# A change to a kernel

A Trainium2 kernel in raw Bass. Each change is traced through the code before it is run; then its result is given, and at the end why.

## The inputs

From the reference program:

~~~python
kernel_name = 'mk_metaformer_d1_conv_nchw256_42d1e8'
~~~

The reference program's inputs, by name, type and shape:

~~~text
x: float32 [4, 256, 64, 64]
L0_conv_wq: float32 [64, 256]
L0_conv_bq: float32 [64]
L0_conv_wk: float32 [64, 256]
L0_conv_bk: float32 [64]
L0_conv_wv: float32 [256, 256]
L0_conv_bv: float32 [256]
L0_ffn_attention_mask: float32 [8, 1, 1, 4096]
L0_ffn_wr: float32 [256, 1]
L0_ffn_br: float32 [1]
L0_ffn_w1: float32 [256, 1024]
L0_ffn_b1: float32 [1024]
L0_ffn_w2: float32 [1024, 256]
L0_ffn_b2: float32 [256]
~~~

## The kernel

This version passes the check below. Parts that the changes do not touch are left out, as marked.

~~~python
from contextlib import ExitStack
import concourse.bass as bass
from concourse import mybir
F32 = mybir.dt.float32
F16 = mybir.dt.float16
I32 = mybir.dt.int32
U32 = mybir.dt.uint32
ALU = mybir.AluOpType
ACT = mybir.ActivationFunctionType
AX = mybir.AxisListType
P = 128
B = 4
N = 4096
C = 256
D = 64
HID = 1024
CC = C // P
HC = HID // P
NT = N // P
KEEP = N // 2
QB = 256
QT = QB // P
NB = N // QB
BLOCKS = B * NB
AHEAD = NB + 1
STEPS = NT // 2
UNITS = QT * (N // 512)
VW = 514
VLO = 258
ROWS = B * KEEP
FB = 256
FT = FB // P
NF = ROWS // FB
RING = 4
NI = NF // RING
SHIFT = 6.0
UNIT_OF = [1, 2, 1, 1, 1, 2, 1, 1, 2, 1, 1, 1, 1, 0, 0, 0]
assert sum(UNIT_OF) == UNITS and len(UNIT_OF) == STEPS
BIG = 100000.0
def build(nc, x, wq, wk, wv, bq, bk, bv, wr, br, w1, b1, w2, b2, out):
    ctx = ExitStack()
    with ctx:
        def sb(name, shape, dt):
            return ctx.enter_context(nc.sbuf_tensor(name, shape, dt))
        def sem(name):
            return ctx.enter_context(nc.semaphore(name))
        packed = nc.dram_tensor("packed", (ROWS, 2), F32, kind="Internal").ap()
        ln_rows = nc.dram_tensor("ln_rows", (B * N, C), F32, kind="Internal").ap()
        x_v = x.rearrange("(k t p) c -> k p t c", p=P, t=QT)
# ... lines 50 to 55 left out
        wq_s = sb("wq_s", [P, 2, CC, P], F16)
        wk_s = sb("wk_s", [P, 2, CC, P], F16)
        wv_s = sb("wv_s", [P, 2, CC, C], F16)
        w1_s = sb("w1_s", [P, 2, CC, HID], F16)
        w2_s = sb("w2_s", [P, 2, HC, C], F16)
        bq_s = sb("bq_s", [P, 1], F32)
        bk_s = sb("bk_s", [P, 1], F32)
        br_s = sb("br_s", [P, 1], F32)
        b1_s = sb("b1_s", [P, HC], F32)
        bv_s = sb("bv_s", [P, QT, C], F32)
        wr_s = sb("wr_s", [P, C], F32)
        b2_s = sb("b2_s", [P, FT, C], F32)
        ka = [sb(f"ka{i}", [P, N], F16) for i in range(2)]
        kb = [sb(f"kb{i}", [P, N], F16) for i in range(2)]
        qa = [sb(f"qa{i}", [P, N], F16) for i in range(2)]
        qb = [sb(f"qb{i}", [P, N], F16) for i in range(2)]
        vs = [sb(f"vs{i}", [P, NT, VW], F16) for i in range(2)]
        xp = sb("xp", [P, QT, C], F32)
        xr = sb("xr", [P, QT, C], F32)
        y32 = sb("y32", [P, QT, C], F32)
        yhl = sb("yhl", [P, 2, QT, C], F16)
        yt = sb("yt", [P, 2, CC, QB], F16)
        st = sb("st", [P, QT, 6], F32)
        mv = sb("mv", [P, QT, 2], F32)
        ve = sb("ve", [P, QT], F32)
        rstd = sb("rstd", [P, QT], F32)
        mhalf = sb("mhalf", [P, QT], F32)
        p32 = sb("p32", [P, 2, 2, QB], F32)
# ... lines 84 to 90 left out
        tb = sb("tb", [P, QT, C], F32)
# ... lines 92 to 96 left out
        wjunk = sb("wjunk", [P, QT, C], F32)
        lnb = sb("lnb", [P, QT, C], F32)
        res = sb("res", [P, QT, C], F32)
# ... lines 100 to 137 left out
        h32, hhi, hlo = p32, phi, plo
        yb = tb
        zb = sb("zb", [P, 2, FT, C], F32)
        stage = vs[1][:, :, :].rearrange("p a b -> p (a b)").bitcast(F32)
        sizes = [CC * P, CC * P, CC * C, CC * HID, HC * C]
        starts = [sum(sizes[:i]) for i in range(len(sizes))]
        staged = [stage[:, a:a + n] for a, n in zip(starts, sizes)]
        split = [w[:, :, :, :].rearrange("p h a b -> p h (a b)") for w in (wq_s, wk_s, wv_s, w1_s, w2_s)]
        bank = [ctx.enter_context(nc.psum_tensor(f"bank{i}", [P, 512], F32)) for i in range(8)]
        s_bank = [bank[0], bank[1]]
        m_bank = [bank[2], bank[3]]
        o_bank = [bank[4], bank[5]]
        r_bank = bank[6]
        p_bank = bank[7]
        h_bank = [bank[0], bank[1]]
        y_bank = [bank[2], bank[3]]
        x_bank = bank[4]
        def f16(b):
            return b[:, :].bitcast(F16)
        weights_in = sem("weights_in")
        xp_in = sem("xp_in")
        xr_in = sem("xr_in")
        consts = sem("consts")
        waits_settled = sem("waits_settled")
        consts_dve = sem("consts_dve")
        w_hi = sem("w_hi")
        w_lo = sem("w_lo")
        var_ready = sem("var_ready")
        dve_p = sem("dve_p")
        rstd_ready = sem("rstd_ready")
        y_ready = sem("y_ready")
        yhi_ready = sem("yhi_ready")
        ylo_ready = sem("ylo_ready")
        t_done = sem("t_done")
        yt_ready = sem("yt_ready")
        kq_done = sem("kq_done")
        kqhi_ready = sem("kqhi_ready")
        kqlo_ready = sem("kqlo_ready")
        v_done = sem("v_done")
        vhi_ready = sem("vhi_ready")
        vlo_ready = sem("vlo_ready")
# ... lines 179 to 218 left out
        E_N = 9
        P_N = 2 * QT
        own_order = [0]
        ROUTE_PARTS = 11
        ROUTE_AT = {0: 0, 2: 1, 4: 2, 6: 3, 8: 4, 10: 5}
        RC_N = 10
        WEIGHTS = 14 * 16
        CONSTS_DVE = 10
        def settled(eng):
            eng.sem_inc(waits_settled, 1)
        block = ctx.enter_context(nc.Block())
        @block.sync
        def _(sp):
            for k, w in enumerate((wq, wk, wv, w1, w2)):
                sp.dma_start(staged[k], w).then_inc(weights_in, 16)
            for s, w in ((bq_s, bq), (bk_s, bk), (br_s, br), (b1_s, b1), (wr_s, wr)):
                sp.dma_start(s[:, :], w).then_inc(weights_in, 16)
            for s, w in ((bv_s, bv), (b2_s, b2)):
                for i in range(2):
                    sp.dma_start(s[:, i, :], w).then_inc(weights_in, 16)
            def of_block(view, k):
                return view[bass.ds(k, 1)].rearrange("k p t c -> p (k t) c")
            def load_projected(h):
                sp.wait_ge(y_ready, h * QT + QT)
                sp.dma_start(xp[:, :, :], of_block(x_v, h)).then_inc(xp_in, 16)
            def load_residual(k):
                sp.wait_ge(dve_e, k * E_N + 3)
                sp.dma_start(xr[:, :, :], of_block(x_v, k)).then_inc(xr_in, 16)
            def store_ln(k):
                sp.wait_ge(ln_ready, k * QT + QT)
                sp.dma_start(of_block(ln_v, k), lnb[:, :, :]).then_inc(ln_out, 16)
            def store_sum(k):
                sp.wait_ge(res_ready, k + 2)
                sp.dma_start(of_block(out_v, k), res[:, :, :]).then_inc(res_out, 16)
            with sp.Fori(0, AHEAD + 1) as h:
                load_projected(h)
            load_residual(0)
            load_projected(AHEAD + 1)
            with sp.Fori(1, BLOCKS - AHEAD - 1) as k:
                load_residual(k)
                load_projected(k + AHEAD + 1)
                store_ln(k - 1)
                store_sum(k - 1)
            with sp.Fori(BLOCKS - AHEAD - 1, BLOCKS) as k:
                load_residual(k)
                store_ln(k - 1)
                store_sum(k - 1)
            store_ln(BLOCKS - 1)
            store_sum(BLOCKS - 1)
            sp.wait_ge(pack_out, (B - 1) * NT * 16)
            def load_ids(f, ring):
                sp.dma_start(idw[:, ring, :, :],
                             packed_v[bass.ds(f, 1)].rearrange("f p t c -> p (f t) c")).then_inc(id_in[ring], 16)
            def load_ids_of(i):
                for ring in range(RING):
                    sp.wait_ge(z_out[ring], i * (FT * 16))
                    load_ids(i * RING + ring, ring)
            for ring in range(RING):
                load_ids(ring, ring)
            with sp.Fori(1, NI - NI // B) as i:
                load_ids_of(i)
            sp.wait_ge(pack_out, B * NT * 16)
            with sp.Fori(NI - NI // B, NI) as i:
                load_ids_of(i)
            sp.wait_ge(ln_out, BLOCKS * 16 + 16)
            sp.wait_ge(res_out, BLOCKS * 16 + 16)
            for ring in range(RING):
                sp.wait_ge(z_out[ring], NI * FT * 16)
        @block.gpsimd
        def _(pool):
            G = nc.gpsimd
# ... lines 290 to 292 left out
            G.iota(cand_i[:, :], pattern=[[1, 15]], base=1, channel_multiplier=0).then_inc(consts, 1)
            pool.wait_ge(consts, 4)
            G.affine_select(out=ident[:, :], in_=ident[:, :], compare_op=ALU.not_equal, fill=1.0,
                            base=0, pattern=[[-1, P]], channel_multiplier=1).then_inc(consts, 1)
            G.affine_select(out=tri16[:, :], in_=tri16[:, :], compare_op=ALU.is_ge, fill=1.0,
                            base=0, pattern=[[-1, P]], channel_multiplier=1).then_inc(consts, 1)
            def project_rstd(h):
                pool.wait_ge(var_ready, h + 1)
                G.tensor_tensor(rstd[:, :], ve[:, :], mhalf[:, :], ALU.pow).then_inc(rstd_ready, 1)
            def project_lo(h):
                pool.wait_ge(yhi_ready, h + 1)
                pool.wait_ge(t_done, h + 1)
                G.tensor_tensor(yhl[:, 1, :, :], y32[:, :, :], yhl[:, 0, :, :], ALU.subtract).then_inc(ylo_ready, 1)
            def end_rstd(k):
                pool.wait_ge(evar_ready, k + 1)
                G.tensor_tensor(erstd[:, :], eve[:, :], mhalf[:, :], ALU.pow).then_inc(erstd_ready, 1)
            def residual(k):
                pool.wait_ge(xr_in, k * 16 + 16)
                G.tensor_tensor(xr[:, :, :], xr[:, :, :], bv_s[:, :, :], ALU.add).then_inc(xr_ready, 1)
            def end_sum(k):
                pool.wait_ge(ln_ready, k * QT + QT)
                pool.wait_ge(res_out, k * 16 + 16)
                G.tensor_tensor(res[:, :, :], tb[:, :, :], lnb[:, :, :], ALU.add).then_inc(res_ready, 1)
            def pack(tiles):
                for t in tiles:
                    G.indirect_dma_start(
                        out=packed, out_offset=bass.IndirectOffsetOnAxis(ap=rowi[:, t:t + 1].bitcast(U32), axis=0),
                        in_=pk[:, t, :], in_offset=None, bounds_check=ROWS - 1, oob_is_err=False,
                    ).then_inc(pack_out, 16)
            def attend(k, first, projects):
                if projects:
                    project_rstd(k + AHEAD)
                if not first:
                    end_rstd(k - 1)
                residual(k)
                if projects:
                    project_lo(k + AHEAD)
                if not first:
                    end_sum(k - 1)
            pool.wait_ge(weights_in, WEIGHTS)
            pool.wait_ge(consts_dve, CONSTS_DVE)
            project_rstd(0)
            project_lo(0)
            with pool.Fori(1, AHEAD) as h:
                project_rstd(h)
                project_lo(h)
            attend(0, True, True)
            with pool.Fori(1, NB) as k:
                attend(k, False, True)
            for b in range(1, B):
                for nb in range(3):
                    attend(b * NB + nb, False, b < B - 1)
                pool.wait_ge(rows_ready, b)
                for nb in range(3, 11):
                    pack(range((nb - 3) * 4, (nb - 2) * 4))
                    attend(b * NB + nb, False, b < B - 1)
                pool.wait_ge(pack_out, b * NT * 16)
                with pool.Fori(11, NB - 1) as nb:
                    attend(b * NB + nb, False, b < B - 1)
# ... lines 352 to 354 left out
            def gather(f, i, ring):
                pool.wait_ge(id_in[ring], i * 16 + 16)
                if not (isinstance(f, int) and f < 2):
                    pool.wait_ge(tlo_ready, f - 1)
                    settled(pool)
                for t in range(FT):
# ... lines 361 to 365 left out
            def scatter(f, ring):
                pool.wait_ge(z_ready, f * FT + FT)
                settled(pool)
                for t in range(FT):
# ... lines 370 to 373 left out
                    ).then_inc(z_out[ring], 16)
            pool.wait_ge(ln_out, BLOCKS * 16 + 16)
            pool.wait_ge(res_out, BLOCKS * 16 + 16)
            def mlp(i, packs, last):
                for ring in range(RING):
# ... lines 379 to 385 left out
            mlp(0, None, False)
            pool.wait_ge(rows_ready, B)
            for i in range(1, 5):
                mlp(i, (i - 1) * 8, False)
# ... lines 390 to 392 left out
        @block.scalar
        def _(act):
            A = nc.scalar
            act.wait_ge(weights_in, WEIGHTS)
            for s, w in zip(staged, split):
                A.copy(w[:, 0, :], s).then_inc(w_hi, 1)
            def y_hi(h):
                act.wait_ge(y_ready, h * QT + QT + 2)
                act.wait_ge(t_done, h + 1)
                A.copy(yhl[:, 0, :, :], y32[:, :, :]).then_inc(yhi_ready, 1)
            def y_t(h):
                act.wait_ge(t_done, h + 2)
                A.copy(yt[:, :, :, :].rearrange("p h c n -> p (h c n)"), f16(p_bank)).then_inc(yt_ready, 1)
            def kq_hi(h, par, nb):
                cols = bass.ds(nb * QB, QB)
                act.wait_ge(kq_done, h + 1)
                A.activation(ka[par][:, cols], p_bank[:, 0:QB], ACT.Identity, bias=bk_s[:, 0:1])
                A.activation(qb[par][:, cols], p_bank[:, QB:2 * QB], ACT.Identity, bias=bq_s[:, 0:1])
                A.activation(qa[par][0:D, cols], p_bank[0:D, QB:2 * QB], ACT.Identity, bias=bq_s[0:D, 0:1]
                             ).then_inc(kqhi_ready, 1)
            def v_hi(h, par, nb):
                act.wait_ge(v_done, h + 1)
                A.copy(vs[par][:, bass.ds(nb * QT, QT), 0:C], p_bank[:, :].rearrange("p (t c) -> p t c", t=QT)
                       ).then_inc(vhi_ready, 1)
            def exponent(t, j):
                act.wait_ge(s_done, t + 1)
                act.wait_ge(lo_done, t + 1)
                A.activation(p32[:, j % 2, :, :].rearrange("p m n -> p (m n)"), s_bank[j % 2][:, :], ACT.Exp
                             ).then_inc(exp_done, 1)
            def p_hi(t, j):
                act.wait_ge(exp_done, t + 3)
                act.wait_ge(pv_done, t + 1)
                A.copy(phi[:, j % 4, :, :], p32[:, j % 2, :, :]).then_inc(hi_done, 1)
            def evacuate(k):
                act.wait_ge(pv_done, k * STEPS + STEPS + 4)
                for i in range(QT):
                    last = A.copy(oe[:, i, :], o_bank[i][:, 0:C + 1])
                last.then_inc(o_read, 1)
            def row(k, par, nb):
                act.wait_ge(row_done, k + 1)
                A.copy(qb[par][D:D + 1, bass.ds(nb * QB, QB)], r_bank[D:D + 1, 0:QB]).then_inc(row_ready, 1)
            def attend(k, following, projected, first=False):
                for j in range(STEPS):
                    t = k * STEPS + j
                    p_hi(t, j)
                    if j + 1 < STEPS or following:
                        exponent(t + 1, (j + 1) % STEPS)
                    if j == 0 and not first:
                        evacuate(k - 1)
                    if j == 13 and following:
                        row(k + 1, *following)
                    if projected:
                        if j == 5:
                            y_hi(k + AHEAD)
                        elif j == 9:
                            y_t(k + AHEAD)
                        elif j == 11:
                            kq_hi(k + AHEAD, *projected)
                        elif j == 14:
                            v_hi(k + AHEAD, *projected)
            y_hi(0)
            y_t(0)
            with act.Fori(0, NB) as h:
                y_hi(h + 1)
                kq_hi(h, 0, h)
                v_hi(h, 0, h)
                y_t(h + 1)
            kq_hi(NB, 1, 0)
            v_hi(NB, 1, 0)
            row(0, 0, 0)
            exponent(0, 0)
            for b in range(B):
# ... lines 465 to 471 left out
            def row_hi(f, ring, i):
                act.wait_ge(f_in[ring], (i + 1) * (FT * 16))
                act.wait_ge(ft_done, f + 1)
                A.copy(thl[:, 0, :, :], rowb[:, ring % 2, :, :]).then_inc(thi_ready, 1)
            def mlp(f, ring, i, last):
                for p in range(HC // 2):
                    q = f * (HC // 2) + p
                    act.wait_ge(h_done, q + 1)
                    act.wait_ge(hlo_ready, q + 1)
                    A.activation(h32[:, p % 2, 0, :], h_bank[p % 2][:, 0:FB], ACT.Gelu_apprx_tanh,
                                 bias=b1_s[:, 2 * p:2 * p + 1])
                    A.activation(h32[:, p % 2, 1, :], h_bank[p % 2][:, FB:2 * FB], ACT.Gelu_apprx_tanh,
                                 bias=b1_s[:, 2 * p + 1:2 * p + 2]).then_inc(gelu_done, 1)
                    act.wait_ge(gelu_done, q + 3)
                    act.wait_ge(w2_done, q + 1)
# ... lines 487 to 496 left out
        def _(dve):
            V = nc.vector
            for s, n in ((y_ready, 2), (ylo_ready, 1), (t_done, 1), (vlo_ready, 1), (exp_done, 2), (lo_done, 2),
# ... lines 500 to 502 left out
                dve.sem_inc(s, n)
            V.memset(ones16[:, :], 1.0).then_inc(consts_dve, 1)
            V.memset(mhalf[:, :], -0.5).then_inc(consts_dve, 1)
            V.memset(zeros[:, :], 0.0).then_inc(consts_dve, 1)
            V.memset(rbase[:, :], 0.0).then_inc(consts_dve, 1)
            dve.wait_ge(consts, 6)
            V.tensor_copy(cand1[:, :], cand_i[:, :]).then_inc(consts_dve, 1)
            V.tensor_copy(tokf[:, :], tok[:, :]).then_inc(consts_dve, 1)
            for n, (s, w) in enumerate(zip(staged, split)):
                dve.wait_ge(w_hi, n + 1)
                V.tensor_tensor(w[:, 1, :], s, w[:, 0, :], ALU.subtract).then_inc(w_lo, 1)
            dve.wait_ge(w_lo, 5)
            for i in range(2):
                V.memset(vs[i][:, :, C:C + 1], 1.0).then_inc(consts_dve, 1)
                V.memset(kb[i][D:D + 1, :], 1.0).then_inc(consts_dve, 1)
            def variance(h):
                dve.wait_ge(xp_in, h * 16 + 16)
                for t in range(QT):
                    V.bn_stats(st[:, t, :], xp[:, t, :]).then_inc(dve_p, 1)
            def var_eps(h):
                dve.wait_ge(dve_p, h * P_N + QT)
                settled(dve)
                for t in range(QT):
                    V.bn_aggr(mv[:, t, :], st[:, t, :]).then_inc(dve_p, 1)
                dve.wait_ge(dve_p, h * P_N + 2 * QT)
                V.tensor_scalar(ve[:, :], mv[:, :, 1], 1e-6, None, ALU.add).then_inc(var_ready, 1)
            def normalise(h):
                dve.wait_ge(rstd_ready, h + 1)
                dve.wait_ge(ylo_ready, h + 1)
                for t in range(QT):
                    V.tensor_scalar(y32[:, t, :], xp[:, t, :], mv[:, t, 0:1], rstd[:, t:t + 1],
                                    ALU.subtract, ALU.mult).then_inc(y_ready, 1)
            def kq_lo(h, par, nb):
                cols = bass.ds(nb * QB, QB)
                dve.wait_ge(kqhi_ready, h + 1)
                V.scalar_tensor_tensor(out=kb[par][0:D, cols], in0=p_bank[0:D, 0:QB], scalar=bk_s[0:D, 0:1],
                                       in1=ka[par][0:D, cols], op0=ALU.add, op1=ALU.subtract)
                V.scalar_tensor_tensor(out=qa[par][D:2 * D, cols], in0=p_bank[D:2 * D, QB:2 * QB],
                                       scalar=bq_s[D:2 * D, 0:1], in1=qb[par][D:2 * D, cols],
                                       op0=ALU.add, op1=ALU.subtract).then_inc(kqlo_ready, 1)
            def v_lo(h, par, nb):
                dve.wait_ge(vhi_ready, h + 1)
                tiles = bass.ds(nb * QT, QT)
                V.tensor_tensor(vs[par][:, tiles, VLO:VLO + C], p_bank[:, :].rearrange("p (t c) -> p t c", t=QT),
                                vs[par][:, tiles, 0:C], ALU.subtract).then_inc(vlo_ready, 1)
            def p_lo(t, j):
                dve.wait_ge(hi_done, t + 1)
                V.tensor_tensor(plo[:, j % 4, :, :], p32[:, j % 2, :, :], phi[:, j % 4, :, :],
                                ALU.subtract).then_inc(lo_done, 1)
            def unit_max(k, u):
                dve.wait_ge(m_done, k * UNITS + u + 1)
                V.tensor_reduce(mpart[:, u // 8, u % 8:u % 8 + 1], m_bank[u % 2][:, :], AX.X, ALU.max
                                ).then_inc(m_read, 1)
            def row_max(k):
                dve.wait_ge(m_read, k * UNITS + UNITS + 2)
                V.tensor_reduce(mrow[:, :], mpart[:, :, :], AX.X, ALU.max).then_inc(dve_m, 1)
                dve.wait_ge(dve_m, k + 1)
                V.tensor_scalar(negm[:, :], mrow[:, :], -1.0, SHIFT, ALU.mult, ALU.add).then_inc(negm_ready, 1)
            def end_block(k, nb, part):
                e0 = k * E_N + E_N
# ... lines 563 to 599 left out
            PART_AT = {1: 0, 2: 1, 4: 2, 5: 3, 6: 4, 7: 5, 8: 6}
            def attend(k, following, projected, ended, routed=None):
                u = 0
                for j in range(STEPS):
                    p_lo(k * STEPS + j, j)
                    if following:
                        for _ in range(UNIT_OF[j]):
                            unit_max(k + 1, u)
                            u += 1
                        if UNIT_OF[j] and u == UNITS:
                            row_max(k + 1)
                    if j in PART_AT and ended is not None:
                        end_block(k - 1, ended, PART_AT[j])
                    if projected:
                        if j == 0:
                            variance(k + AHEAD)
                        elif j == 3:
                            var_eps(k + AHEAD)
                        elif j == 4:
                            normalise(k + AHEAD)
                        elif j == 12:
                            kq_lo(k + AHEAD, *projected)
                        elif j == 15:
                            v_lo(k + AHEAD, *projected)
                    if routed and j in ROUTE_AT and routed[1] + ROUTE_AT[j] < ROUTE_PARTS:
                        route(routed[0], routed[1] + ROUTE_AT[j])
            def route(b, part):
                def own(ins):
                    ins.then_inc(dve_r, 1)
                    own_order[0] += 1
                    dve.wait_ge(dve_r, own_order[0])
# ... lines 631 to 641 left out
                def rank_of(col_sums, prefix):
                    own(V.tensor_tensor_scan(csum[:, :], zeros[:, :], col_sums, 0.0, ALU.add, ALU.add))
                    own(V.tensor_tensor(cexc[:, :], csum[:, :], col_sums, ALU.subtract))
                    own(V.tensor_tensor(rank[:, :], cexc[:, :], prefix, ALU.add))
# ... lines 646 to 699 left out
                    own(V.tensor_tensor(rowf[:, :], rowf[:, :], take[:, :], ALU.add))
                    own(V.tensor_scalar(rbase[:, :], rbase[:, :], float(KEEP), None, ALU.add))
                    V.tensor_copy(rowi[:, :], rowf[:, :]).then_inc(rows_ready, 1)
            variance(0)
            var_eps(0)
            normalise(0)
            with dve.Fori(0, NB) as h:
                variance(h + 1)
                var_eps(h + 1)
                normalise(h + 1)
                kq_lo(h, 0, h)
                v_lo(h, 0, h)
            kq_lo(NB, 1, 0)
            v_lo(NB, 1, 0)
            for u in range(UNITS):
                unit_max(0, u)
            row_max(0)
# ... lines 717 to 732 left out
            def row_lo(f, ring):
                dve.wait_ge(thi_ready, f + 1)
                V.tensor_tensor(thl[:, 1, :, :], rowb[:, ring % 2, :, :], thl[:, 0, :, :], ALU.subtract
                                ).then_inc(tlo_ready, 1)
            def rows_t(f, ring):
                dve.wait_ge(ft_done, f + 2)
                V.tensor_copy(tt[:, ring % 2, :, :, :].rearrange("p h c n -> p (h c n)"), f16(x_bank)
                              ).then_inc(tt_ready, 1)
# ... lines 741 to 777 left out
        @block.tensor
        def _(pe):
            mm = nc.tensor.matmul
            pe.wait_ge(w_lo, 5)
            pe.wait_ge(consts, 6)
            pe.wait_ge(consts_dve, CONSTS_DVE)
            TERMS = ((0, 0), (0, 1), (1, 0))
            def transpose_y(h):
                pe.wait_ge(ylo_ready, h + 2)
                pe.wait_ge(vlo_ready, h + 1)
                for s in range(2):
                    for c in range(CC):
                        for t in range(QT):
                            at = (s * CC + c) * QB + t * P
                            last = nc.tensor.transpose(f16(p_bank)[:, at:at + P], yhl[:, s, t, c * P:(c + 1) * P],
                                                       ident[:, :])
                last.then_inc(t_done, 1)
            def project_kq(h):
                pe.wait_ge(yt_ready, h + 1)
                for s, w in enumerate((wk_s, wq_s)):
                    for n, (a, c2) in enumerate(TERMS):
                        for c in range(CC):
                            last = mm(p_bank[:, s * QB:(s + 1) * QB], w[:, a, c, :], yt[:, c2, c, :],
                                      start=(n == 0 and c == 0), stop=(n == 2 and c == CC - 1))
                last.then_inc(kq_done, 1)
            def project_v(h):
                pe.wait_ge(kqlo_ready, h + 1)
                for t in range(QT):
                    for n, (a, c2) in enumerate(TERMS):
                        for c in range(CC):
                            last = mm(p_bank[:, t * C:(t + 1) * C], yt[:, a, c, t * P:(t + 1) * P], wv_s[:, c2, c, :],
                                      start=(n == 0 and c == 0), stop=(n == 2 and c == CC - 1))
                last.then_inc(v_done, 1)
            def scores(t, par, nb, j):
                pe.wait_ge(exp_done, t + 1)
                cols = bass.ds(nb * QB, QB)
                for m in range(2):
                    keys = slice((2 * j + m) * P, (2 * j + m + 1) * P)
                    o = s_bank[j % 2][:, m * QB:(m + 1) * QB]
                    mm(o, ka[par][:, keys], qa[par][:, cols], start=True, stop=False)
                    last = mm(o, kb[par][0:D + 1, keys], qb[par][0:D + 1, cols], start=False, stop=True)
                last.then_inc(s_done, 1)
            def unit(k, par, nb, u):
                pe.wait_ge(m_read, k * UNITS + u + 1)
                mm(m_bank[u % 2][:, :], qa[par][:, bass.ds(nb * QB + (u // 8) * P, P)],
                   ka[par][:, (u % 8) * 512:(u % 8 + 1) * 512], start=True, stop=True).then_inc(m_done, 1)
            def max_row(k):
                pe.wait_ge(negm_ready, k + 1)
                for i in range(QT):
                    last = mm(r_bank[D:D + 1, i * P:(i + 1) * P], negm[:, i:i + 1], ident[:, :], start=True, stop=True)
                last.then_inc(row_done, 1)
            def p_v(t, par, j):
                pe.wait_ge(lo_done, t + 3)
                for m in range(2):
                    v_hi1 = vs[par][:, 2 * j + m, 0:C + 1]
# ... lines 833 to 854 left out
            def attend(k, par, nb, following, projects, routed=None):
                u = 0
                for j in range(STEPS):
                    t = k * STEPS + j
                    if j + 2 < STEPS:
                        scores(t + 2, par, nb, j + 2)
                    elif following:
                        if j == STEPS - 2:
                            pe.wait_ge(row_ready, k + 2)
                        scores(t + 2, *following, j + 2 - STEPS)
                    if following:
                        for _ in range(UNIT_OF[j]):
                            unit(k + 1, *following, u)
                            u += 1
                        if j == 13:
                            max_row(k + 1)
                    if j == 0:
                        pe.wait_ge(o_read, k + 1)
                    p_v(t, par, j)
                    if projects:
                        if j == 7:
                            transpose_y(k + AHEAD)
                        elif j == 9:
                            project_kq(k + AHEAD)
                        elif j == 12:
                            project_v(k + AHEAD)
                    if routed and j in ROUTE_AT and routed[1] + ROUTE_AT[j] < RC_N:
                        route_sums(routed[0], routed[1] + ROUTE_AT[j])
            def image_ready(b):
                pe.wait_ge(kqlo_ready, b * NB + NB)
                pe.wait_ge(vlo_ready, b * NB + NB + 1)
            transpose_y(0)
            with pe.Fori(0, NB) as h:
                project_kq(h)
                project_v(h)
                transpose_y(h + 1)
            project_kq(NB)
            project_v(NB)
            image_ready(0)
            for u in range(UNITS):
                unit(0, 0, 0, u)
            max_row(0)
            pe.wait_ge(row_ready, 1)
            for j in range(2):
                scores(j, 0, 0, j)
# ... lines 900 to 912 left out
            def transpose_rows(f):
                pe.wait_ge(tlo_ready, f + 1)
                pe.wait_ge(tt_ready, f + 1)
                for h in range(2):
                    for c in range(CC):
# ... lines 918 to 967 left out
def kernel(**inputs):
# ... lines 969 to 972 left out
    wide = lambda v, n: np.ascontiguousarray(np.broadcast_to(v.reshape(1, -1), (P, n)))
    def by_rows(w):
        k, n = w.shape
        return np.ascontiguousarray(w.reshape(k // P, P, n).transpose(1, 0, 2).reshape(P, -1))
    def twice(v):
        return np.ascontiguousarray(np.concatenate([v, v], axis=-1))
    arrays = {
# ... lines 980 to 985 left out
        "bv": wide(a["L0_conv_bv"], C),
        "wr": wide(a["L0_ffn_wr"], C),
        "br": wide(a["L0_ffn_br"], 1),
        "w1": by_rows(a["L0_ffn_w1"]),
        "b1": np.ascontiguousarray(a["L0_ffn_b1"].reshape(HC, P).T),
        "w2": by_rows(a["L0_ffn_w2"]),
        "b2": wide(a["L0_ffn_b2"], C),
    }
    nc = bacc.Bacc("TRN2", target_bir_lowering=False, num_devices=1)
    args = {k: nc.dram_tensor(f"in_{k}", v.shape, F32, kind="ExternalInput").ap() for k, v in arrays.items()}
    args["out"] = nc.dram_tensor("out_rows", (B * N, C), F32, kind="ExternalOutput").ap()
# ... lines 997 to 1001 left out
~~~

## The check

Each version is built for the chip and then run in the instruction-level simulator with its race detector on. The run must end, and the outputs must be finite and agree with the reference within bounds. A version can fail by a data race, a semaphore race, a deadlock, NaN or inf, wrong values, a read of memory that it has not written, or a refusal by the build. The simulator fills memory that was never written with NaN and refuses most reads of bytes that still belong to an earlier tile.

## Change 1, to the kernel above

~~~diff
--- before.py
+++ after.py
@@ -33,11 +33,14 @@
 NF = ROWS // FB
 RING = 4
 NI = NF // RING
+MLP_W = CC * HID + HC * C
+PAIRS = NB // 2
+PIECE = MLP_W // PAIRS
 SHIFT = 6.0
 UNIT_OF = [1, 2, 1, 1, 1, 2, 1, 1, 2, 1, 1, 1, 1, 0, 0, 0]
 assert sum(UNIT_OF) == UNITS and len(UNIT_OF) == STEPS
 BIG = 100000.0
-def build(nc, x, wq, wk, wv, bq, bk, bv, wr, br, w1, b1, w2, b2, out):
+def build(nc, x, wq, wk, wv, bq, bk, bv, wr, br, w12, b1, b2, out):
     ctx = ExitStack()
     with ctx:
         def sb(name, shape, dt):
@@ -56,8 +59,9 @@
         wq_s = sb("wq_s", [P, 2, CC, P], F16)
         wk_s = sb("wk_s", [P, 2, CC, P], F16)
         wv_s = sb("wv_s", [P, 2, CC, C], F16)
-        w1_s = sb("w1_s", [P, 2, CC, HID], F16)
-        w2_s = sb("w2_s", [P, 2, HC, C], F16)
+        w12_s = sb("w12_s", [P, 2, MLP_W], F16)
+        w1_s = w12_s[:, :, 0:CC * HID].rearrange("p h (a b) -> p h a b", a=CC)
+        w2_s = w12_s[:, :, CC * HID:MLP_W].rearrange("p h (a b) -> p h a b", a=HC)
         bq_s = sb("bq_s", [P, 1], F32)
         bk_s = sb("bk_s", [P, 1], F32)
         br_s = sb("br_s", [P, 1], F32)
@@ -138,23 +142,34 @@
         h32, hhi, hlo = p32, phi, plo
         yb = tb
         zb = sb("zb", [P, 2, FT, C], F32)
-        stage = vs[1][:, :, :].rearrange("p a b -> p (a b)").bitcast(F32)
-        sizes = [CC * P, CC * P, CC * C, CC * HID, HC * C]
+        def halves(b, a):
+            return b[:, :, :].rearrange("p t c -> p (t c)").bitcast(F16).rearrange("p (h a n) -> p h a n", h=2, a=a)
+        xp2 = [xp, lnb]
+        y322 = [y32, tb]
+        yhl2 = [yhl, halves(res, QT)]
+        yt2 = [yt, halves(wjunk, CC)]
+        sizes = [CC * P, CC * P, CC * C]
         starts = [sum(sizes[:i]) for i in range(len(sizes))]
+        stage = p32[:, :, :, :].rearrange("p a b c -> p (a b c)")
         staged = [stage[:, a:a + n] for a, n in zip(starts, sizes)]
-        split = [w[:, :, :, :].rearrange("p h a b -> p h (a b)") for w in (wq_s, wk_s, wv_s, w1_s, w2_s)]
+        split = [w[:, :, :, :].rearrange("p h a b -> p h (a b)") for w in (wq_s, wk_s, wv_s)]
+        mlp_stage = vs[1][:, QT:NT, :].rearrange("p a b -> p (a b)").bitcast(F32)
         bank = [ctx.enter_context(nc.psum_tensor(f"bank{i}", [P, 512], F32)) for i in range(8)]
         s_bank = [bank[0], bank[1]]
         m_bank = [bank[2], bank[3]]
         o_bank = [bank[4], bank[5]]
         r_bank = bank[6]
         p_bank = bank[7]
+        t_bank2, kq_bank2, v_bank2 = s_bank, m_bank, o_bank
         h_bank = [bank[0], bank[1]]
         y_bank = [bank[2], bank[3]]
         x_bank = bank[4]
         def f16(b):
             return b[:, :].bitcast(F16)
         weights_in = sem("weights_in")
+        smalls_in = sem("smalls_in")
+        mlp_w_in = sem("mlp_w_in")
+        first_in = [sem(f"first_in{i}") for i in range(2)]
         xp_in = sem("xp_in")
         xr_in = sem("xr_in")
         consts = sem("consts")
@@ -222,25 +237,27 @@
         ROUTE_PARTS = 11
         ROUTE_AT = {0: 0, 2: 1, 4: 2, 6: 3, 8: 4, 10: 5}
         RC_N = 10
-        WEIGHTS = 14 * 16
-        CONSTS_DVE = 10
+        WEIGHTS = 5 * 16
+        SMALLS = 7 * 16
+        CONSTS_DVE = 9
         def settled(eng):
             eng.sem_inc(waits_settled, 1)
         block = ctx.enter_context(nc.Block())
         @block.sync
         def _(sp):
-            for k, w in enumerate((wq, wk, wv, w1, w2)):
-                sp.dma_start(staged[k], w).then_inc(weights_in, 16)
-            for s, w in ((bq_s, bq), (bk_s, bk), (br_s, br), (b1_s, b1), (wr_s, wr)):
-                sp.dma_start(s[:, :], w).then_inc(weights_in, 16)
-            for s, w in ((bv_s, bv), (b2_s, b2)):
-                for i in range(2):
-                    sp.dma_start(s[:, i, :], w).then_inc(weights_in, 16)
             def of_block(view, k):
                 return view[bass.ds(k, 1)].rearrange("k p t c -> p (k t) c")
+            def load_first(h, r):
+                if not isinstance(h, int) or h > 0:
+                    sp.wait_ge(y_ready, h * QT)
+                sp.dma_start(xp2[r][:, :, :], of_block(x_v, h)).then_inc(first_in[r], 16)
             def load_projected(h):
                 sp.wait_ge(y_ready, h * QT + QT)
                 sp.dma_start(xp[:, :, :], of_block(x_v, h)).then_inc(xp_in, 16)
+            def load_piece(i):
+                sp.wait_ge(w_hi, len(split) + i)
+                cols = bass.ds(i * PIECE, PIECE)
+                sp.dma_start(mlp_stage[:, cols], w12[:, cols]).then_inc(mlp_w_in, 16)
             def load_residual(k):
                 sp.wait_ge(dve_e, k * E_N + 3)
                 sp.dma_start(xr[:, :, :], of_block(x_v, k)).then_inc(xr_in, 16)
@@ -250,8 +267,25 @@
             def store_sum(k):
                 sp.wait_ge(res_ready, k + 2)
                 sp.dma_start(of_block(out_v, k), res[:, :, :]).then_inc(res_out, 16)
-            with sp.Fori(0, AHEAD + 1) as h:
-                load_projected(h)
+            for k, w in enumerate((wk, wq, wv)):
+                sp.dma_start(staged[(1, 0, 2)[k]], w).then_inc(weights_in, 16)
+                if k == 0:
+                    load_first(0, 0)
+            for s, w in ((bq_s, bq), (bk_s, bk)):
+                sp.dma_start(s[:, :], w).then_inc(weights_in, 16)
+            load_first(1, 1)
+            with sp.Fori(1, PAIRS) as i:
+                for r in range(2):
+                    load_first(2 * i + r, r)
+                load_piece(i - 1)
+            load_first(NB, 0)
+            load_piece(PAIRS - 1)
+            for s, w in ((br_s, br), (b1_s, b1), (wr_s, wr)):
+                sp.dma_start(s[:, :], w).then_inc(smalls_in, 16)
+            for s, w in ((bv_s, bv), (b2_s, b2)):
+                for i in range(2):
+                    sp.dma_start(s[:, i, :], w).then_inc(smalls_in, 16)
+            load_projected(AHEAD)
             load_residual(0)
             load_projected(AHEAD + 1)
             with sp.Fori(1, BLOCKS - AHEAD - 1) as k:
@@ -299,6 +333,12 @@
             def project_rstd(h):
                 pool.wait_ge(var_ready, h + 1)
                 G.tensor_tensor(rstd[:, :], ve[:, :], mhalf[:, :], ALU.pow).then_inc(rstd_ready, 1)
+            def first_lo(h, r):
+                pool.wait_ge(yhi_ready, h + 1)
+                if not isinstance(h, int) or h > 0:
+                    pool.wait_ge(t_done, h)
+                G.tensor_tensor(yhl2[r][:, 1, :, :], y322[r][:, :, :], yhl2[r][:, 0, :, :], ALU.subtract
+                                ).then_inc(ylo_ready, 1)
             def project_lo(h):
                 pool.wait_ge(yhi_ready, h + 1)
                 pool.wait_ge(t_done, h + 1)
@@ -329,13 +369,21 @@
                     project_lo(k + AHEAD)
                 if not first:
                     end_sum(k - 1)
-            pool.wait_ge(weights_in, WEIGHTS)
             pool.wait_ge(consts_dve, CONSTS_DVE)
             project_rstd(0)
-            project_lo(0)
-            with pool.Fori(1, AHEAD) as h:
-                project_rstd(h)
-                project_lo(h)
+            project_rstd(1)
+            for h in range(2):
+                first_lo(h, h)
+                project_rstd(h + 2)
+            with pool.Fori(1, PAIRS - 1) as i:
+                for r in range(2):
+                    first_lo(2 * i + r, r)
+                    project_rstd(2 * i + r + 2)
+            first_lo(NB - 2, 0)
+            project_rstd(NB)
+            first_lo(NB - 1, 1)
+            first_lo(NB, 0)
+            pool.wait_ge(smalls_in, SMALLS)
             attend(0, True, True)
             with pool.Fori(1, NB) as k:
                 attend(k, False, True)
@@ -393,9 +441,14 @@
         @block.scalar
         def _(act):
             A = nc.scalar
-            act.wait_ge(weights_in, WEIGHTS)
-            for s, w in zip(staged, split):
-                A.copy(w[:, 0, :], s).then_inc(w_hi, 1)
+            def first_y_hi(h, r):
+                act.wait_ge(y_ready, h * QT + QT + 2)
+                if not isinstance(h, int) or h > 0:
+                    act.wait_ge(t_done, h)
+                A.copy(yhl2[r][:, 0, :, :], y322[r][:, :, :]).then_inc(yhi_ready, 1)
+            def first_y_t(h, r):
+                act.wait_ge(t_done, h + 2)
+                A.copy(yt2[r][:, :, :, :].rearrange("p h c n -> p (h c n)"), f16(t_bank2[r])).then_inc(yt_ready, 1)
             def y_hi(h):
                 act.wait_ge(y_ready, h * QT + QT + 2)
                 act.wait_ge(t_done, h + 1)
@@ -403,16 +456,16 @@
             def y_t(h):
                 act.wait_ge(t_done, h + 2)
                 A.copy(yt[:, :, :, :].rearrange("p h c n -> p (h c n)"), f16(p_bank)).then_inc(yt_ready, 1)
-            def kq_hi(h, par, nb):
+            def kq_hi(h, par, nb, kq_bank=p_bank):
                 cols = bass.ds(nb * QB, QB)
                 act.wait_ge(kq_done, h + 1)
-                A.activation(ka[par][:, cols], p_bank[:, 0:QB], ACT.Identity, bias=bk_s[:, 0:1])
-                A.activation(qb[par][:, cols], p_bank[:, QB:2 * QB], ACT.Identity, bias=bq_s[:, 0:1])
-                A.activation(qa[par][0:D, cols], p_bank[0:D, QB:2 * QB], ACT.Identity, bias=bq_s[0:D, 0:1]
+                A.activation(ka[par][:, cols], kq_bank[:, 0:QB], ACT.Identity, bias=bk_s[:, 0:1])
+                A.activation(qb[par][:, cols], kq_bank[:, QB:2 * QB], ACT.Identity, bias=bq_s[:, 0:1])
+                A.activation(qa[par][0:D, cols], kq_bank[0:D, QB:2 * QB], ACT.Identity, bias=bq_s[0:D, 0:1]
                              ).then_inc(kqhi_ready, 1)
-            def v_hi(h, par, nb):
+            def v_hi(h, par, nb, v_bank=p_bank):
                 act.wait_ge(v_done, h + 1)
-                A.copy(vs[par][:, bass.ds(nb * QT, QT), 0:C], p_bank[:, :].rearrange("p (t c) -> p t c", t=QT)
+                A.copy(vs[par][:, bass.ds(nb * QT, QT), 0:C], v_bank[:, :].rearrange("p (t c) -> p t c", t=QT)
                        ).then_inc(vhi_ready, 1)
             def exponent(t, j):
                 act.wait_ge(s_done, t + 1)
@@ -450,15 +503,31 @@
                             kq_hi(k + AHEAD, *projected)
                         elif j == 14:
                             v_hi(k + AHEAD, *projected)
-            y_hi(0)
-            y_t(0)
-            with act.Fori(0, NB) as h:
-                y_hi(h + 1)
-                kq_hi(h, 0, h)
-                v_hi(h, 0, h)
-                y_t(h + 1)
-            kq_hi(NB, 1, 0)
-            v_hi(NB, 1, 0)
+            def first(h, r, behind):
+                kq_hi(h, 0, h, kq_bank2[r])
+                first_y_t(h + 1, 1 - r)
+                if behind > 1:
+                    first_y_hi(h + 2, r)
+                v_hi(h, 0, h, v_bank2[r])
+            def piece_hi(i):
+                act.wait_ge(mlp_w_in, i * 16 + 16)
+                cols = bass.ds(i * PIECE, PIECE)
+                A.copy(w12_s[:, 0, cols], mlp_stage[:, cols]).then_inc(w_hi, 1)
+            first_y_hi(0, 0)
+            act.wait_ge(weights_in, WEIGHTS)
+            for s, w in zip(staged, split):
+                A.copy(w[:, 0, :], s).then_inc(w_hi, 1)
+            first_y_t(0, 0)
+            first_y_hi(1, 1)
+            with act.Fori(0, PAIRS - 1) as i:
+                for r in range(2):
+                    first(2 * i + r, r, NB)
+                piece_hi(i)
+            for r in range(2):
+                first(NB - 2 + r, r, 2 - r)
+            piece_hi(PAIRS - 1)
+            kq_hi(NB, 1, 0, kq_bank2[0])
+            v_hi(NB, 1, 0, v_bank2[0])
             row(0, 0, 0)
             exponent(0, 0)
             for b in range(B):
@@ -508,15 +577,15 @@
             dve.wait_ge(consts, 6)
             V.tensor_copy(cand1[:, :], cand_i[:, :]).then_inc(consts_dve, 1)
             V.tensor_copy(tokf[:, :], tok[:, :]).then_inc(consts_dve, 1)
-            for n, (s, w) in enumerate(zip(staged, split)):
-                dve.wait_ge(w_hi, n + 1)
-                V.tensor_tensor(w[:, 1, :], s, w[:, 0, :], ALU.subtract).then_inc(w_lo, 1)
-            dve.wait_ge(w_lo, 5)
+            V.memset(vs[0][:, :, C:C + 1], 1.0).then_inc(consts_dve, 1)
             for i in range(2):
-                V.memset(vs[i][:, :, C:C + 1], 1.0).then_inc(consts_dve, 1)
                 V.memset(kb[i][D:D + 1, :], 1.0).then_inc(consts_dve, 1)
+            def first_variance(i, r):
+                dve.wait_ge(first_in[r], i * 16 + 16)
+                for t in range(QT):
+                    V.bn_stats(st[:, t, :], xp2[r][:, t, :]).then_inc(dve_p, 1)
             def variance(h):
-                dve.wait_ge(xp_in, h * 16 + 16)
+                dve.wait_ge(xp_in, (h - AHEAD) * 16 + 16)
                 for t in range(QT):
                     V.bn_stats(st[:, t, :], xp[:, t, :]).then_inc(dve_p, 1)
             def var_eps(h):
@@ -532,18 +601,25 @@
                 for t in range(QT):
                     V.tensor_scalar(y32[:, t, :], xp[:, t, :], mv[:, t, 0:1], rstd[:, t:t + 1],
                                     ALU.subtract, ALU.mult).then_inc(y_ready, 1)
-            def kq_lo(h, par, nb):
+            def first_normalise(h, r):
+                dve.wait_ge(rstd_ready, h + 1)
+                if not isinstance(h, int) or h > 0:
+                    dve.wait_ge(ylo_ready, h)
+                for t in range(QT):
+                    V.tensor_scalar(y322[r][:, t, :], xp2[r][:, t, :], mv[:, t, 0:1], rstd[:, t:t + 1],
+                                    ALU.subtract, ALU.mult).then_inc(y_ready, 1)
+            def kq_lo(h, par, nb, kq_bank=p_bank):
                 cols = bass.ds(nb * QB, QB)
                 dve.wait_ge(kqhi_ready, h + 1)
-                V.scalar_tensor_tensor(out=kb[par][0:D, cols], in0=p_bank[0:D, 0:QB], scalar=bk_s[0:D, 0:1],
+                V.scalar_tensor_tensor(out=kb[par][0:D, cols], in0=kq_bank[0:D, 0:QB], scalar=bk_s[0:D, 0:1],
                                        in1=ka[par][0:D, cols], op0=ALU.add, op1=ALU.subtract)
-                V.scalar_tensor_tensor(out=qa[par][D:2 * D, cols], in0=p_bank[D:2 * D, QB:2 * QB],
+                V.scalar_tensor_tensor(out=qa[par][D:2 * D, cols], in0=kq_bank[D:2 * D, QB:2 * QB],
                                        scalar=bq_s[D:2 * D, 0:1], in1=qb[par][D:2 * D, cols],
                                        op0=ALU.add, op1=ALU.subtract).then_inc(kqlo_ready, 1)
-            def v_lo(h, par, nb):
+            def v_lo(h, par, nb, v_bank=p_bank):
                 dve.wait_ge(vhi_ready, h + 1)
                 tiles = bass.ds(nb * QT, QT)
-                V.tensor_tensor(vs[par][:, tiles, VLO:VLO + C], p_bank[:, :].rearrange("p (t c) -> p t c", t=QT),
+                V.tensor_tensor(vs[par][:, tiles, VLO:VLO + C], v_bank[:, :].rearrange("p (t c) -> p t c", t=QT),
                                 vs[par][:, tiles, 0:C], ALU.subtract).then_inc(vlo_ready, 1)
             def p_lo(t, j):
                 dve.wait_ge(hi_done, t + 1)
@@ -700,17 +776,41 @@
                     own(V.tensor_tensor(rowf[:, :], rowf[:, :], take[:, :], ALU.add))
                     own(V.tensor_scalar(rbase[:, :], rbase[:, :], float(KEEP), None, ALU.add))
                     V.tensor_copy(rowi[:, :], rowf[:, :]).then_inc(rows_ready, 1)
-            variance(0)
-            var_eps(0)
-            normalise(0)
-            with dve.Fori(0, NB) as h:
-                variance(h + 1)
-                var_eps(h + 1)
-                normalise(h + 1)
-                kq_lo(h, 0, h)
-                v_lo(h, 0, h)
-            kq_lo(NB, 1, 0)
-            v_lo(NB, 1, 0)
+            def first(i, r, behind):
+                h = 2 * i + r
+                if behind > 1:
+                    first_normalise(h + 2, r)
+                kq_lo(h, 0, h, kq_bank2[r])
+                if behind > 2:
+                    first_variance(i + 1 + r, 1 - r)
+                    var_eps(h + 3)
+                v_lo(h, 0, h, v_bank2[r])
+            def piece_lo(i):
+                dve.wait_ge(w_hi, len(split) + i + 1)
+                cols = bass.ds(i * PIECE, PIECE)
+                V.tensor_tensor(w12_s[:, 1, cols], mlp_stage[:, cols], w12_s[:, 0, cols], ALU.subtract
+                                ).then_inc(w_lo, 1)
+            for h in range(2):
+                first_variance(0, h)
+                var_eps(h)
+                first_normalise(h, h)
+            first_variance(1, 0)
+            var_eps(2)
+            for n, (s, w) in enumerate(zip(staged, split)):
+                dve.wait_ge(w_hi, n + 1)
+                V.tensor_tensor(w[:, 1, :], s, w[:, 0, :], ALU.subtract).then_inc(w_lo, 1)
+            with dve.Fori(0, PAIRS - 1) as i:
+                for r in range(2):
+                    first(i, r, NB)
+                piece_lo(i)
+            for r in range(2):
+                first(PAIRS - 1, r, 2 - r)
+            piece_lo(PAIRS - 1)
+            kq_lo(NB, 1, 0, kq_bank2[0])
+            v_lo(NB, 1, 0, v_bank2[0])
+            dve.wait_ge(w_lo, len(split) + PAIRS)
+            V.memset(vs[1][:, :, C:C + 1], 1.0)
+            dve.wait_ge(smalls_in, SMALLS)
             for u in range(UNITS):
                 unit_max(0, u)
             row_max(0)
@@ -778,36 +878,55 @@
         @block.tensor
         def _(pe):
             mm = nc.tensor.matmul
-            pe.wait_ge(w_lo, 5)
             pe.wait_ge(consts, 6)
             pe.wait_ge(consts_dve, CONSTS_DVE)
             TERMS = ((0, 0), (0, 1), (1, 0))
-            def transpose_y(h):
-                pe.wait_ge(ylo_ready, h + 2)
-                pe.wait_ge(vlo_ready, h + 1)
+            def y_transposes(to, y):
                 for s in range(2):
                     for c in range(CC):
                         for t in range(QT):
                             at = (s * CC + c) * QB + t * P
-                            last = nc.tensor.transpose(f16(p_bank)[:, at:at + P], yhl[:, s, t, c * P:(c + 1) * P],
+                            last = nc.tensor.transpose(f16(to)[:, at:at + P], y[:, s, t, c * P:(c + 1) * P],
                                                        ident[:, :])
                 last.then_inc(t_done, 1)
-            def project_kq(h):
-                pe.wait_ge(yt_ready, h + 1)
+            def kq_products(to, y):
                 for s, w in enumerate((wk_s, wq_s)):
                     for n, (a, c2) in enumerate(TERMS):
                         for c in range(CC):
-                            last = mm(p_bank[:, s * QB:(s + 1) * QB], w[:, a, c, :], yt[:, c2, c, :],
+                            last = mm(to[:, s * QB:(s + 1) * QB], w[:, a, c, :], y[:, c2, c, :],
                                       start=(n == 0 and c == 0), stop=(n == 2 and c == CC - 1))
                 last.then_inc(kq_done, 1)
-            def project_v(h):
-                pe.wait_ge(kqlo_ready, h + 1)
+            def v_products(to, y):
                 for t in range(QT):
                     for n, (a, c2) in enumerate(TERMS):
                         for c in range(CC):
-                            last = mm(p_bank[:, t * C:(t + 1) * C], yt[:, a, c, t * P:(t + 1) * P], wv_s[:, c2, c, :],
+                            last = mm(to[:, t * C:(t + 1) * C], y[:, a, c, t * P:(t + 1) * P], wv_s[:, c2, c, :],
                                       start=(n == 0 and c == 0), stop=(n == 2 and c == CC - 1))
                 last.then_inc(v_done, 1)
+            def first_transpose(h, r):
+                pe.wait_ge(ylo_ready, h + 2)
+                if not isinstance(h, int) or h > 1:
+                    pe.wait_ge(yt_ready, h - 1)
+                y_transposes(t_bank2[r], yhl2[r])
+            def first_kq(h, r):
+                pe.wait_ge(yt_ready, h + 1)
+                if not isinstance(h, int) or h > 1:
+                    pe.wait_ge(kqlo_ready, h - 1)
+                kq_products(kq_bank2[r], yt2[r])
+            def first_v(h, r):
+                if not isinstance(h, int) or h > 0:
+                    pe.wait_ge(vlo_ready, h)
+                v_products(v_bank2[r], yt2[r])
+            def transpose_y(h):
+                pe.wait_ge(ylo_ready, h + 2)
+                pe.wait_ge(vlo_ready, h + 1)
+                y_transposes(p_bank, yhl)
+            def project_kq(h):
+                pe.wait_ge(yt_ready, h + 1)
+                kq_products(p_bank, yt)
+            def project_v(h):
+                pe.wait_ge(kqlo_ready, h + 1)
+                v_products(p_bank, yt)
             def scores(t, par, nb, j):
                 pe.wait_ge(exp_done, t + 1)
                 cols = bass.ds(nb * QB, QB)
@@ -883,14 +1002,25 @@
             def image_ready(b):
                 pe.wait_ge(kqlo_ready, b * NB + NB)
                 pe.wait_ge(vlo_ready, b * NB + NB + 1)
-            transpose_y(0)
-            with pe.Fori(0, NB) as h:
-                project_kq(h)
-                project_v(h)
-                transpose_y(h + 1)
-            project_kq(NB)
-            project_v(NB)
-            image_ready(0)
+            def first(h, r, behind):
+                first_v(h, r)
+                first_kq(h + 1, 1 - r)
+                if behind > 1:
+                    first_transpose(h + 2, r)
+            first_transpose(0, 0)
+            first_transpose(1, 1)
+            pe.wait_ge(w_lo, len(split))
+            first_kq(0, 0)
+            for h in range(2):
+                first(h, h, NB)
+            with pe.Fori(1, PAIRS - 1) as i:
+                for r in range(2):
+                    first(2 * i + r, r, NB)
+            for r in range(2):
+                first(NB - 2 + r, r, 2 - r)
+            first_v(NB, 0)
+            pe.wait_ge(kqlo_ready, AHEAD)
+            pe.wait_ge(vlo_ready, AHEAD + 1)
             for u in range(UNITS):
                 unit(0, 0, 0, u)
             max_row(0)
@@ -986,9 +1116,8 @@
         "bv": wide(a["L0_conv_bv"], C),
         "wr": wide(a["L0_ffn_wr"], C),
         "br": wide(a["L0_ffn_br"], 1),
-        "w1": by_rows(a["L0_ffn_w1"]),
+        "w12": np.ascontiguousarray(np.concatenate([by_rows(a["L0_ffn_w1"]), by_rows(a["L0_ffn_w2"])], axis=1)),
         "b1": np.ascontiguousarray(a["L0_ffn_b1"].reshape(HC, P).T),
-        "w2": by_rows(a["L0_ffn_w2"]),
         "b2": wide(a["L0_ffn_b2"], C),
     }
     nc = bacc.Bacc("TRN2", target_bir_lowering=False, num_devices=1)
~~~

### Trace

1. The diff in order.
   - Constants: MLP_W=2048+2048=4096, PAIRS=8, PIECE=512. `w12` replaces w1 and w2; `w1_s` and `w2_s` become views of `w12_s`.
   - Second buffers by alias: xp2=[xp,lnb], y322=[y32,tb], yhl2=[yhl,res], yt2=[yt,wjunk]. The q/k/v weight stage moves to p32, the MLP stage to vs[1] tiles 2 to 31. Prologue banks: transposes 0/1, kq 2/3, v 4/5.
   - Semaphores smalls_in, mlp_w_in and first_in[2]; WEIGHTS 80, SMALLS 112, CONSTS_DVE 9.
   - Sync: load_first, load_piece, new load order. Pool: first_lo and an unrolled prologue. ACT: first_y_hi, first_y_t, piece_hi. DVE: first_variance, first_normalise, piece_lo, moved memset of vs[1]. PE: first_transpose, first_kq, first_v and two end waits. Host: the concatenated w12.

2. Sizes and views. p32 holds 2*2*256=1024 fp32, and the three sizes are 256+256+512=1024. `mlp_stage` has 30*514/2=7710 fp32 columns, of which 4096 are used, and its start (1028 fp16) is a whole number of fp32. `res` and `wjunk` hold 512 fp32 = 1024 fp16 = 2*2*256. A transpose output is 1024 fp16, one 2 KiB bank. SBUF does not grow. w1 fills columns 0..2047 of w12 and w2 the rest, as the views expect.

3. Counts of constants and DMAs. consts_dve: four memsets, cand1, tokf, the vs[0] memset, two kb memsets: 9. weights_in: three weights and two biases, 80. smalls_in: 3+4 transfers, 112. Each of these totals is waited for whole. For mlp_w_in, `sp.wait_ge(w_hi, len(split) + i)` needs piece_hi(i-1), which itself waited for i*16, so one piece is in flight. For first_in[r], load h waits y_ready 2h; y_ready starts at 2 and equals 2h after normalise(h-2), which consumed the previous load. One in flight there too. No wait can be met by a different transfer.

4. Does load h overwrite live data? h=2 waits y_ready>=4, normalise(0) finished; h=9 waits 18, normalise(7); h=16 waits 32, normalise(14). Correct. load_projected(17) waits 36 = 2+34, after normalise(16), and gives xp_in 16, matching `(h - AHEAD) * 16 + 16` at h=17.

5. Single buffers st, mv, ve and rstd under deeper overlap: could var_eps(h+1) come before normalise(h)? DVE order is var/eps/norm 0, then 1, then var/eps 2; in the loop `first_normalise(h + 2, r)` precedes `first_variance(i + 1 + r, 1 - r)` and var_eps(h+3). Thus norm 2, eps 3, norm 3, eps 4. Pool overwrites rstd only after the next var_ready, later on the strict-FIFO DVE queue than the normalise that read it. Index check: h=0 gives (1,1), block 3; h=1 gives (2,0), block 4; h=13 gives (8,0), block 16, whose wait of 144 equals nine even loads. bn_aggr's mv is covered by the dve_p wait.

6. y322 and yhl2 reuse. first_normalise(h) waits ylo_ready>=h; from initial 1 this means lo(h-2), which followed yhi(h-2). Both readers are closed. first_y_hi(h) and first_lo(h) wait t_done>=h, so transpose h-2 is done. At h=1 these need only the initial value, and the buffer is fresh. y_ready>=2h+4 marks block h normalised.

7. yt2 and the PSUM banks. Transpose h waits ylo_ready>=h+2, meaning lo(h), and yt_ready>=h-1, bank h-2 evacuated. first_kq(h) waits yt_ready>=h+1 and kqlo_ready>=h-1; kq_lo follows kq_hi, so both readers of that bank finished. first_v(h) waits vlo_ready>=h, where initial 1 plus blocks 0..h-2 gives h. first_y_t(h) overwrites yt2 used by kq and v of h-2: PE order is v(h-2), kq(h-1), transpose(h), and the Trainium skill's TensorE page has matmuls complete in program order, so t_done>=h+2 covers them. Within a bank the two kq groups are sequential, so the second start cannot break an open sum.

8. Can the prologue lock? PE runs transposes 0 and 1 first; transpose 1 needs lo(1), which needs ACT y_hi(1), placed after y_t(0), which needs transpose 0 only. Pool's rstd2 follows lo0 and var_eps 2 needs only load 2. DVE's split waits sit after ACT's y_hi(0), which needs norm 0, issued earlier.
   Block 0 in the loop: norm2, kq_hi0/kq_lo0, var_eps3, rstd3, lo2, transpose2. ACT's y_hi(2) needs norm2, ahead of kq_lo0 on DVE; v_hi(0) needs v(0), issued before PE waits for yt 2. Forward progress.
   Loads behind pieces: load 4 comes after load_piece(0), needing w_hi 3; load 6 after load_piece(1), needing w_hi 4, which piece_hi(0) gives once ACT finishes block 1. ACT then needs norm3 only. DVE wants load 6 at h=3, later. At the end load 16 follows load_piece(6), needing w_hi 9 from piece_hi(5), after block 11; DVE wants it at h=13. The chain closes without a cycle.
   The tails match: lo 0..16, rstd 0..16, kq and v 0..16.

9. Staging aliases. ACT's v_hi(16) writes vs[1] tiles 0,1 only. The memset of column C follows w_lo>=11, which follows every DMA, ACT read and DVE read of the stage. It raises no semaphore; PE reads that column for image 1 after later increments of the same FIFO DVE queue. v_hi(17) into tiles 2,3 comes through v_done, which depends on later DVE work. exponent(0) into p32 follows scores, hence w_lo 3. The MLP's w12 reads are downstream of w_lo 11.
   The printed later writes to res and the end-of-block reuse of tb, lnb and wjunk come at attend(1), downstream of the prologue; end_block is partly left out.

10. Leaving the prologue. PE waits kqlo_ready>=17 and vlo_ready>=18, freeing banks 2..5; banks 0,1 were last read by y_t(16), waited for as yt_ready 17 in first_kq(16). Steady counts at h=17: y_hi waits y_ready 38 and t_done 18, project_lo t_done 18, normalise ylo_ready 18, transpose_y vlo_ready 18; each is initial plus the prologue's increments.

11. Bias reads. ACT waits weights_in before bk_s and bq_s; DVE gets them through w_hi. bv_s is behind Pool's smalls_in wait, wr_s and br_s behind DVE's, and ACT's b1_s is downstream of DVE increments after that wait.

12. Forecast. The riskiest new access is first_y_t overwriting wjunk while PE might still multiply from it; `act.wait_ge(t_done, h + 2)` with PE program order closes it. Next is the uncounted vs[1] memset, closed by queue order and the w_lo wait. No fault remains in the printed lines, so a pass is expected, with slight doubt over aliases in unprinted parts.

Verdict before the run: it passes the check (chance of passing: 87 in 100).

### Result

The version passed the check.

## Why change 1 passed

A near version failed with a semaphore race:

~~~text
SemaphoreRace: DVE (I-3597) waits for semaphore $103 xp_in >= 16, which can be met by SP (I-53) (incremented it to 16) and also by SP (I-59) (incremented it to 32): on hardware the wait may pass after either.
~~~

From that version to this one (the hunks that bear on the fault; one other is left out):

~~~diff
--- before.py
+++ after.py
@@ -170,4 +170,5 @@
         smalls_in = sem("smalls_in")
         mlp_w_in = sem("mlp_w_in")
+        first_in = [sem(f"first_in{i}") for i in range(2)]
         xp_in = sem("xp_in")
         xr_in = sem("xr_in")
@@ -250,9 +251,10 @@
                 if not isinstance(h, int) or h > 0:
                     sp.wait_ge(y_ready, h * QT)
-                sp.dma_start(xp2[r][:, :, :], of_block(x_v, h)).then_inc(xp_in, 16)
+                sp.dma_start(xp2[r][:, :, :], of_block(x_v, h)).then_inc(first_in[r], 16)
             def load_projected(h):
                 sp.wait_ge(y_ready, h * QT + QT)
                 sp.dma_start(xp[:, :, :], of_block(x_v, h)).then_inc(xp_in, 16)
             def load_piece(i):
+                sp.wait_ge(w_hi, len(split) + i)
                 cols = bass.ds(i * PIECE, PIECE)
                 sp.dma_start(mlp_stage[:, cols], w12[:, cols]).then_inc(mlp_w_in, 16)
@@ -579,8 +581,12 @@
             for i in range(2):
                 V.memset(kb[i][D:D + 1, :], 1.0).then_inc(consts_dve, 1)
-            def variance(h, x_in=xp):
-                dve.wait_ge(xp_in, h * 16 + 16)
+            def first_variance(i, r):
+                dve.wait_ge(first_in[r], i * 16 + 16)
                 for t in range(QT):
-                    V.bn_stats(st[:, t, :], x_in[:, t, :]).then_inc(dve_p, 1)
+                    V.bn_stats(st[:, t, :], xp2[r][:, t, :]).then_inc(dve_p, 1)
+            def variance(h):
+                dve.wait_ge(xp_in, (h - AHEAD) * 16 + 16)
+                for t in range(QT):
+                    V.bn_stats(st[:, t, :], xp[:, t, :]).then_inc(dve_p, 1)
             def var_eps(h):
                 dve.wait_ge(dve_p, h * P_N + QT)
@@ -771,10 +777,11 @@
                     own(V.tensor_scalar(rbase[:, :], rbase[:, :], float(KEEP), None, ALU.add))
                     V.tensor_copy(rowi[:, :], rowf[:, :]).then_inc(rows_ready, 1)
-            def first(h, r, behind):
+            def first(i, r, behind):
+                h = 2 * i + r
                 if behind > 1:
                     first_normalise(h + 2, r)
                 kq_lo(h, 0, h, kq_bank2[r])
                 if behind > 2:
-                    variance(h + 3, xp2[1 - r])
+                    first_variance(i + 1 + r, 1 - r)
                     var_eps(h + 3)
                 v_lo(h, 0, h, v_bank2[r])
@@ -785,8 +792,8 @@
                                 ).then_inc(w_lo, 1)
             for h in range(2):
-                variance(h, xp2[h])
+                first_variance(0, h)
                 var_eps(h)
                 first_normalise(h, h)
-            variance(2)
+            first_variance(1, 0)
             var_eps(2)
             for n, (s, w) in enumerate(zip(staged, split)):
@@ -795,8 +802,8 @@
             with dve.Fori(0, PAIRS - 1) as i:
                 for r in range(2):
-                    first(2 * i + r, r, NB)
+                    first(i, r, NB)
                 piece_lo(i)
             for r in range(2):
-                first(NB - 2 + r, r, 2 - r)
+                first(PAIRS - 1, r, 2 - r)
             piece_lo(PAIRS - 1)
             kq_lo(NB, 1, 0, kq_bank2[0])
~~~

The easiest place to break is the prologue's loads. `load_first(0, 0)` waits for nothing, and `load_first(1, 1)` waits for `y_ready` >= 2, a value DVE's opening `sem_inc` already gives. Both transfers can therefore be in flight together.

In the near version both incremented `xp_in`, and DVE's first `variance` waited for 16. The message says I-53 or I-59 can meet that wait; these are likely loads 0 and 1. The rule comes from the message. The Trainium skill's DMA page gives the chip reason: a load's 16 increments come from engines finishing independently, so another load's early ones can fill the count while `xp` is still stale.

The passing version uses `.then_inc(first_in[r], 16)` and `dve.wait_ge(first_in[r], i * 16 + 16)`. Load h reuses its semaphore only after `y_ready` >= 2h, meaning normalise(h-2) is done, so its predecessor there, load h-2, was already waited for. `xp_in` now starts with load 17, hence `(h - AHEAD) * 16 + 16`.

The original kernel shared `xp_in` safely because load h waited for `y_ready` 2h+2, normalise(h-1).

`sp.wait_ge(w_hi, len(split) + i)` similarly keeps one MLP piece in flight. The near version lacked it, so pieces 0 and 1 could likely overlap on `mlp_w_in`; that race is not run.

The trace in hindsight. The forecast was right. Step 3 decided it: it found one load in flight per `first_in[r]` and one piece on `mlp_w_in`. Step 5 confirmed the indices, with block 16 waiting for 144, nine loads.
Step 8 is false in "ACT then needs norm3 only": `first(1, 1, NB)` also waits for `kq_done` 2, `t_done` 4 and `v_done` 2. The no-cycle finding stands.
Step 10 is false in "banks 0,1 were last read by y_t(16)": bank 1 was last read by y_t(15). The wait still covers both. Its "each is initial plus the prologue's increments" is also false for `y_ready` 38: the initial 2 plus the prologue's 34 give 36, and the last 2 come from block 17's own `normalise`. The other three counts are as stated.
Step 9's alias claim for `tb`, `lnb` and `wjunk` rested partly on the left-out `end_block`. The pass settles that doubt for the simulator only.

To carry over. When a single-buffered DMA load becomes double-buffered, check how many transfers on each semaphore can be in flight before the consumer's first wait, counting waits already met by initial increments; give each buffer its own semaphore where two can overlap.
